# A change to a kernel

A Trainium2 kernel in Tile. Each change is traced through the code before it is run; then its result is given, and at the end why.

## The inputs

The reference program's inputs, by name, type and shape:

~~~text
L0_attn_x: float32 [4, 512, 128]
L0_attn_w_down_q: float32 [64, 128]
L0_attn_w_down_kv: float32 [64, 128]
L0_attn_w_up_q: float32 [1024, 64]
L0_attn_w_up_k: float32 [1024, 64]
L0_attn_w_up_v: float32 [1024, 64]
L0_attn_w_out: float32 [128, 1024]
L0_attn_ln_scale: float32 [128]
L0_attn_ln_bias: float32 [128]
L0_ffn_gate_w: float32 [8, 128]
L0_ffn_gate_b: float32 [8]
L0_ffn_w1: float32 [8, 128, 512]
L0_ffn_b1: float32 [8, 512]
L0_ffn_w3: float32 [8, 128, 512]
L0_ffn_b3: float32 [8, 512]
L0_ffn_w2: float32 [8, 256, 128]
L0_ffn_b2: float32 [8, 128]
L0_ffn_sw1: float32 [128, 512]
L0_ffn_sb1: float32 [512]
L0_ffn_sw3: float32 [128, 512]
L0_ffn_sb3: float32 [512]
L0_ffn_sw2: float32 [256, 128]
L0_ffn_sb2: float32 [128]
L1_attn_Wq: float32 [128, 128]
L1_attn_bq: float32 [128]
L1_attn_Wk: float32 [128, 128]
L1_attn_bk: float32 [128]
L1_attn_Wv: float32 [128, 128]
L1_attn_bv: float32 [128]
L1_attn_Wo: float32 [128, 128]
L1_attn_bo: float32 [128]
L1_attn_beta: float32 [16]
L1_ffn_router_w: float32 [8, 128]
L1_ffn_lora_down: float32 [8, 16, 128]
L1_ffn_lora_up: float32 [8, 128, 16]
L2_attn_W_q: float32 [128, 128]
L2_attn_b_q: float32 [128]
L2_attn_W_k: float32 [128, 128]
L2_attn_b_k: float32 [128]
L2_attn_W_v: float32 [128, 128]
L2_attn_b_v: float32 [128]
L2_attn_W_o: float32 [128, 128]
L2_attn_b_o: float32 [128]
L2_ffn_Wg: float32 [128, 8]
L2_ffn_W1: float32 [8, 128, 512]
L2_ffn_W2: float32 [8, 512, 128]
L3_attn_Wq: float32 [128, 128]
L3_attn_bq: float32 [128]
L3_attn_Wk: float32 [128, 128]
L3_attn_bk: float32 [128]
L3_attn_Wv: float32 [128, 128]
L3_attn_bv: float32 [128]
L3_attn_Wo: float32 [128, 128]
L3_attn_bo: float32 [128]
L3_ffn_W_r: float32 [128, 128]
L3_ffn_W_k: float32 [128, 128]
L3_ffn_W_v: float32 [128, 128]
L3_ffn_mu_r: float32 [128]
L3_ffn_mu_k: float32 [128]
~~~

## The kernel

This version passes the check below. Parts that the changes do not touch are left out, as marked.

~~~python
import math
from contextlib import ExitStack
from types import SimpleNamespace
import numpy as np
import concourse.bass as bass
import concourse.tile as tile
from concourse import mybir
from concourse._compat import with_exitstack
F32 = mybir.dt.float32
AF = mybir.ActivationFunctionType
ALU = mybir.AluOpType
AX = mybir.AxisListType
PSUM = bass.MemoryType.PSUM
P = 128
B, S, D = 4, 512, 128
NT = S // P
EPS = 1e-5
NE = 8
# ... lines 19 to 24 left out
CAP = S // NE
HID = 512
ROOM = B * S + P
def done(b):
    return (b + 1) * 2 * S // P + NE - 1
NTL = done(B - 1)
NEG = -1.0e30
WHOLE = 1.5 * 2.0**23
def shape_constants():
# ... lines 34 to 42 left out
    c["iota"] = np.broadcast_to(np.arange(NE * CAP), (P, NE * CAP))
    c["slot0"] = np.broadcast_to(CAP * np.arange(NE), (P, NE))
    c["slot01"] = np.broadcast_to((2 * CAP * np.arange(NE)[None] + CAP * np.arange(2)[:, None]).ravel(), (P, 2 * NE))
# ... lines 46 to 50 left out
    c["first"] = np.broadcast_to(NE - e, (P, NE))
# ... lines 52 to 93 left out
def laid_out(i):
# ... lines 95 to 98 left out
    w13 = [both(k).reshape(n, D, L0_I, 2).transpose(1, 0, 3, 2) for k in ("w1", "w3")]
# ... lines 100 to 105 left out
    a["w2"] = both("w2").reshape(n, 2, P, D).transpose(2, 0, 1, 3)
# ... lines 107 to 118 left out
        up.append(np.stack([w.T, swapped.T], axis=1))
# ... lines 120 to 167 left out
def tile_macaron(ctx: ExitStack, tc: tile.TileContext, a: dict, out: bass.AP):
# ... lines 169 to 174 left out
    nc.vector.tensor_reduce(top, worst, AX.X, ALU.max)
# ... lines 176 to 179 left out
    bad = look.tile([1, 1], mybir.dt.int32, tag="bad", name="bad")
# ... lines 181 to 188 left out
def program(ctx: ExitStack, tc: tile.TileContext, a: dict, out: bass.AP, worst):
# ... lines 190 to 205 left out
    def load(pool, key, shape=None, rows=None, later=None):
        src = a[key]
        shape = list(src.shape) if shape is None else shape
        t = pool.tile(shape, F32, tag="w_" + key, name="w_" + key)
# ... lines 210 to 262 left out
    def ranks(v, n):
# ... lines 264 to 272 left out
        nc.vector.tensor_reduce(rank, gt, AX.X, ALU.add)
# ... lines 274 to 281 left out
    def exps(logits, n):
        mx = tiny.tile([P, n], F32, tag="mx", name="mx")
        nc.vector.tensor_reduce(mx, logits, AX.X, ALU.max)
# ... lines 285 to 288 left out
    def to_shares(ex, n):
        sm = tiny.tile([P, n], F32, tag="sm", name="sm")
        nc.vector.tensor_reduce(sm, ex, AX.X, ALU.add)
# ... lines 292 to 301 left out
    def expert(w, work, b, e, xnT, comb):
# ... lines 303 to 309 left out
                t1 = work.tile([P, S], F32, tag="t1", name="t1", bufs=3)
# ... lines 311 to 322 left out
        for t in range(NT):
            for c in range(2):
                nc.tensor.matmul(po[:, t * P : (t + 1) * P], lhsT=h[:, c, t * P : (t + 1) * P], rhs=w["w2"][:, e, c, :], start=(c == 0), stop=(c == 1))
# ... lines 326 to 349 left out
    def by_expert(w, rooms, key):
        sorted_x, sorted_y = rooms
        I32 = mybir.dt.int32
# ... lines 353 to 356 left out
        rows = kept([P, B, 2, NT], "rows")
# ... lines 358 to 365 left out
        sent = []
        group = f"rows{key}"
        def apart(k):
            k = k.ins
            if sent:
                tc.declare_no_dep(k, group=group, reason="rows of their own")
            tc.add_to_no_dep_group(group, k)
            sent.append(k)
        def route(b, work, rows_pool=None, slow=False):
# ... lines 375 to 413 left out
            at = work.tile([P, NT, NE], F32, tag="at", name="at")
# ... lines 415 to 418 left out
            nc.vector.tensor_reduce(rows[:, b], mine, AX.X, ALU.add)
# ... lines 420 to 422 left out
            def weigh():
# ... lines 424 to 427 left out
                nc.vector.tensor_reduce(share[:, b], part, AX.X, ALU.add)
# ... lines 429 to 458 left out
        def common(b, work):
# ... lines 460 to 466 left out
                    t1 = work.tile([P, S], F32, tag="t1", name="t1", bufs=3)
# ... lines 468 to 481 left out
            for t in range(NT):
                for c in range(2):
                    nc.tensor.matmul(po[:, t * P : (t + 1) * P], lhsT=h[:, c, t * P : (t + 1) * P], rhs=w["w2"][:, NE, c, :], start=(c == 0), stop=(c == 1))
# ... lines 485 to 495 left out
        def plan(work):
# ... lines 497 to 501 left out
            for e in range(NE):
                r = nc.values_load(ibase[0:1, e : e + 1], engines=(ENG.SP,), min_val=0, max_val=ROOM * NE - P, skip_runtime_bounds_check_because="an expert's end")
# ... lines 504 to 515 left out
            first = work.tile([P, B, NE], F32, tag="first", name="first")
            nc.vector.tensor_reduce(first, low, AX.X, ALU.add)
            ahead = work.tile([P, B], F32, tag="ahead", name="ahead")
            nc.vector.tensor_reduce(ahead, made[:, :B, :], AX.X, ALU.add)
            nc.vector.tensor_tensor(first, first, ahead.unsqueeze(2).to_broadcast([P, B, NE]), ALU.add)
            lead = work.tile([P, B * NE], F32, tag="lead", name="lead")
            by = lead.rearrange("p (b e) -> p b e", b=B)
            nc.vector.tensor_tensor(by, made[:, :B, :], first, ALU.subtract)
            nc.vector.scalar_tensor_tensor(by, by, float(P), w["c_room"].unsqueeze(1).to_broadcast([P, B, NE]), ALU.mult, ALU.add)
            nc.vector.tensor_tensor(run, first, run, ALU.add)
# ... lines 526 to 534 left out
            nc.vector.tensor_reduce(who, steps, AX.X, ALU.add)
# ... lines 536 to 545 left out
            def places():
# ... lines 547 to 555 left out
                for b in range(B):
                    at = []
                    for k, table in enumerate((start, own, other)):
# ... lines 559 to 561 left out
                        nc.vector.tensor_reduce(v, mine, AX.X, ALU.add)
# ... lines 563 to 571 left out
        def tiles(work, iwho, later=()):
# ... lines 573 to 575 left out
            def fetch(u):
                xs = work.tile([P, 2, D], F32, tag="xs", name="xs", bufs=5)
                for k, i in enumerate(units[u]):
                    r = nc.values_load(iwho[0:1, 1, i : i + 1], engines=(ENG.SP,), min_val=0, max_val=ROOM * NE - P, skip_runtime_bounds_check_because="a tile's row")
                    got = nc.sync.dma_start(out=xs[:, k, :], in_=sorted_x[bass.ds(r, P), :]).ins
                    for s in sent:
# ... lines 582 to 604 left out
                nc.vector.tensor_tensor(v[:, :n], pa[:, :n, :], st[u]["t1"][:, :n], ALU.mult)
# ... lines 606 to 614 left out
            def down(u, part):
# ... lines 616 to 626 left out
                for k in range(n):
                    for c in range(2):
                        nc.tensor.matmul(py[:, k * P : (k + 1) * P], lhsT=st[u]["hT"][:, (2 * k + c) * P : (2 * k + c + 1) * P], rhs=w["w2"][:, bass.ds(st[u]["e"][k], 1), c].rearrange("p o d -> p (o d)"), start=(c == 0), stop=(c == 1))
                y = work.tile([P, 2, D], F32, tag="ys", name="ys", bufs=3)
# ... lines 631 to 661 left out
        def back(b, work, late=3):
# ... lines 663 to 666 left out
            for t in range(NT):
                for j in range(2):
                    y = work.tile([P, D], F32, tag="yg", name="yg", bufs=5)
                    nc.gpsimd.indirect_dma_start(out=y, out_offset=None, in_=sorted_y[: done(b) * P, :], in_offset=bass.IndirectOffsetOnAxis(ap=ito[:, b, j, t : t + 1], axis=0), bounds_check=done(b) * P - 1, oob_is_err=False)
                    got.append((t, j, y))
                    if len(got) > late:
# ... lines 673 to 678 left out
    def chain(*parts):
        for p in parts:
            yield from p
# ... lines 682 to 693 left out
    def l0_attn(w, work):
# ... lines 695 to 697 left out
        NP = L0_H // 2
# ... lines 699 to 702 left out
        def begin(b):
# ... lines 704 to 720 left out
            U = work.tile([P, NP, S], F32, tag="U", name="U")
# ... lines 722 to 725 left out
        def prepare(hp, cT):
# ... lines 727 to 737 left out
            for n, _ in heads_of(hp):
                nm = tiny.tile([P, NT], F32, tag="nm", name="nm", bufs=2)
                for t2 in range(NT // 2):
# ... lines 741 to 744 left out
                    nc.vector.tensor_reduce(nm[:, 2 * t2 : 2 * t2 + 2], sc, AX.X, ALU.max, negate=True)
# ... lines 746 to 754 left out
        late = []
        def attend(hp, V, U, sums):
            for n, h in heads_of(hp):
# ... lines 758 to 765 left out
                if late:
                    late.pop()()
# ... lines 768 to 777 left out
                late.append(values)
        def end(b, U, sums):
            late.pop()()
# ... lines 781 to 791 left out
        made = {0: begin(0)}
        in_turns(prepare(0, made[0][0]))
        for n, (b, hp) in enumerate(todo):
            ahead = []
            if n + 1 < len(todo):
                b1, hp1 = todo[n + 1]
                if hp1 == 0:
                    made[b1] = begin(b1)
                ahead = [prepare(hp1, made[b1][0])]
            in_turns(attend(hp, *made[b][1:]), *ahead)
            if hp == NP - 1:
                end(b, *made[b][2:])
# ... lines 804 to 853 left out
    def l0_attn_quick(w, work, head, made, first, early, late):
# ... lines 855 to 857 left out
        NP = L0_H // 2
# ... lines 859 to 875 left out
        def end(b, U, sums):
# ... lines 877 to 904 left out
        raw, qk = first
        ends, begins, side = [], [], iter(())
# ... lines 907 to 915 left out
        for n, (b, hp) in enumerate(todo):
# ... lines 917 to 922 left out
            for half in range(2):
                pTs.append(work.tile([P, 2, 2, S], F32, tag="pT", name="pT", bufs=3))
                for t in (2 * half, 2 * half + 1):
                    if t == NT - 1 and n + 1 < len(todo):
                        if n + 2 < len(todo):
                            b1, hp1 = todo[n + 2]
                            if hp1 == 0:
                                finish(chain(*begins))
# ... lines 931 to 933 left out
            if advance(ends):
                side = late(b - 1)
# ... lines 936 to 944 left out
            if advance(ends):
                side = late(b - 1)
            else:
                aside(2)
            if hp == NP - 1:
                finish(side)
                ends.append(end(b, U, sums))
# ... lines 952 to 957 left out
        finish(chain(*ends))
        return late(B - 1)
    deep = [4]
    def normed_parts(b, work, got, engine=nc.vector, bufs=None):
# ... lines 962 to 979 left out
    def lora(b, w, work):
# ... lines 981 to 994 left out
        gate = tiny.tile([P, 1], F32, tag="gate1", name="gate1", bufs=4)
        nc.vector.tensor_reduce(gate, ex[:, 0, :], AX.X, ALU.add)
# ... lines 997 to 1000 left out
        nc.scalar.activation(dT, pd, AF.Identity, scale=gate)
# ... lines 1002 to 1017 left out
    held = []
    def l1_attn(s, w, work, qkv):
# ... lines 1020 to 1038 left out
        else:
# ... lines 1040 to 1042 left out
            def add_up(m):
                nc.vector.tensor_reduce(scf[:, :, m], prs[m].rearrange("p t (h d) -> p (t h) d", d=DH), AX.X, ALU.add)
# ... lines 1045 to 1053 left out
            nc.vector.tensor_reduce(mx, scf, AX.X, ALU.max)
# ... lines 1055 to 1061 left out
            nc.vector.tensor_reduce(sm, scf, AX.X, ALU.add)
# ... lines 1063 to 1083 left out
    def l1_row(b, w, work, qkv):
        return chain(lora(b, w, work), l1_attn(b, w, work, qkv), lora(b, w, work))
    def padded_attn(n, w, work, causal):
# ... lines 1087 to 1097 left out
        def begin(b):
# ... lines 1099 to 1112 left out
        def prepare(g, xnT, got):
# ... lines 1114 to 1121 left out
            for t in range(NT):
# ... lines 1123 to 1130 left out
                for j2 in range(NJ // 2):
                    nc.vector.tensor_reduce(nm[:, t, 2 * j2 : 2 * j2 + 2, DH], sc[j2][:, :, :cols], AX.X, ALU.max, negate=True)
# ... lines 1133 to 1139 left out
        late = []
        def attend(b, g, U, qa, kT):
            pTs = [work.tile([P, 2, NT, S], F32, tag="pT", name="pT", bufs=2) for _ in range(NJ // 2)]
            for t in range(NT):
# ... lines 1144 to 1154 left out
                if t == 0 and late:
                    late.pop()()
# ... lines 1157 to 1164 left out
            late.append(values)
        def end(b, U):
            late.pop()()
# ... lines 1168 to 1182 left out
        made, ready = {0: begin(0)}, []
        in_turns(prepare(0, made[0][0], ready))
        for n, (b, g) in enumerate(todo):
            ahead, got = [], []
            if n + 1 < len(todo):
                b1, g1 = todo[n + 1]
                if g1 == 0:
                    made[b1] = begin(b1)
                ahead = [prepare(g1, made[b1][0], got)]
            in_turns(attend(b, g, made[b][1], *ready), *ahead)
            if g == NG - 1:
                end(b, made[b][1])
            ready = got
    def heads_at_once(rows, w, work, tasks, w3, late):
# ... lines 1197 to 1206 left out
        def begin(k):
# ... lines 1208 to 1268 left out
        def end(k):
# ... lines 1270 to 1282 left out
        def end_all(k):
# ... lines 1284 to 1288 left out
            xn = late().tile([P, NT, D], F32, tag="xns", name="xns", bufs=2)
            xnT = keep.tile([P, S], F32, tag=f"xnT{b}", name=f"xnT{b}")
            mixed = [late().tile([P, S], F32, tag=f"t{m}", name=f"t{m}") for m in range(2)]
            kT = late().tile([P, S], F32, tag="kT3", name="kT3")
# ... lines 1293 to 1322 left out
            for i in range(2):
                lo = max(cols[i].start, 1)
                for m in (1, 0):
                    t0 = mixed[m]
                    nc.vector.tensor_scalar(t0[:, lo : cols[i].stop], xnT[:, lo - 1 : cols[i].stop - 1], w3["nmu"][:, m : m + 1], None, ALU.mult)
                    nc.vector.scalar_tensor_tensor(t0[:, cols[i]], xnT[:, cols[i]], w3["l3_mu"][:, m : m + 1], t0[:, cols[i]], ALU.mult, ALU.add)
            xr, xk = mixed
            halves = []
            rr = late().tile([P, S], F32, tag="r3", name="r3")
            for i in range(2):
                pkr = big()
                nc.tensor.matmul(pkr[:, 0, :N], lhsT=w3["l3_wk"], rhs=xk[:, cols[i]], start=True, stop=True)
                for j, t in enumerate(tiles[i]):
                    nc.tensor.matmul(pkr[:, 1, j * P : (j + 1) * P], lhsT=xr[:, t * P : (t + 1) * P], rhs=w3["l3_wr"], start=True, stop=True)
# ... lines 1337 to 1342 left out
            for i in range(2):
                pv = spare()
                for j, t in enumerate(tiles[i]):
                    nc.tensor.matmul(pv[:, j * P : (j + 1) * P], lhsT=kT[:, t * P : (t + 1) * P], rhs=w3["l3_wv"], start=True, stop=True)
# ... lines 1347 to 1363 left out
        def add_stream(name, unit, after=(), ready=0.0, first=False):
            s = SimpleNamespace(name=name, unit=unit, after=set(after), ready=ready)
            streams.insert(0 if first else len(streams), s)
        def through_with(name, ready):
            for o in streams:
                if name in o.after:
                    o.after.discard(name)
# ... lines 1371 to 1383 left out
        def side(room):
            while room > 0:
                s = next((s for s in streams if not s.after and s.ready <= now[0]), None)
# ... lines 1387 to 1389 left out
        for name, unit, after in tasks:
            if name.startswith("begin"):
                k = int(name[5:])
                unit = begin(k)
                after = list(after) + ([f"end{k - 2}"] if k > 1 else []) + ([f"begin{k - 1}"] if k else [])
            add_stream(name, unit, after)
            if name.startswith("begin") and k < len(rows) - 1:
                add_stream(f"end{k}", end(k), [f"turn{k}.{NG - 1}"])
        todo = [(k, *s) for k in range(len(rows)) for s in steps_of(k)]
        pTs, waiting, po = {}, [], []
        i = 0
        def values():
            n = waiting.pop(0)
            k, g, parts, ends = todo[n]
# ... lines 1404 to 1407 left out
            if ends:
                U = work.tile([P, S], F32, tag="U", name="U", bufs=3)
# ... lines 1410 to 1414 left out
        while i < len(todo) or waiting or streams:
            going = i < len(todo) and todo[i][0] in made
            if going:
                busy[0] = True
                k, g, parts, ends = todo[i]
# ... lines 1420 to 1433 left out
            elif not going:
                busy[0] = False
                able = [s for s in streams if not s.after]
                s = next((s for s in able if s.ready <= now[0]), None)
                if s is None:
                    s = min(able, key=lambda s: s.ready)
# ... lines 1440 to 1449 left out
    def l2_gates(sh, m, n, gt):
        pick = tiny.tile([P, n, NE], F32, tag="pick", name="pick", bufs=1)
        nc.vector.scalar_tensor_tensor(pick, sh, 0.5, m, ALU.mult, ALU.mult)
        nc.vector.tensor_reduce(gt, pick, AX.X, ALU.add)
# ... lines 1454 to 1461 left out
        nc.tensor.matmul(before, lhsT=w["c_before"], rhs=m, start=True, stop=False)
        nc.tensor.matmul(before[:, 1:, :], lhsT=w["c_ones"], rhs=sofar, start=False, stop=True)
    def l2_slots(before, m, n, first, none):
        pos = tiny.tile([P, n, NE], F32, tag="pos", name="pos", bufs=1)
        nc.vector.tensor_tensor(pos, before, m, ALU.mult)
        place = tiny.tile([P, n], F32, tag="place", name="place", bufs=2)
        nc.vector.tensor_reduce(place, pos, AX.X, ALU.add)
        slot = tiny.tile([P, n], F32, tag="slot", name="slot", bufs=2)
        k = first.shape[1]
        split = lambda v: v.rearrange("p (i t) e -> p i t e", i=k)
        at = tiny.tile([P, n, NE], F32, tag="at2", name="at2", bufs=1)
        nc.vector.tensor_tensor(split(at), split(m), first.unsqueeze(2).to_broadcast([P, k, n // k, NE]), ALU.mult)
        nc.vector.tensor_reduce(slot, at, AX.X, ALU.add)
        nc.vector.tensor_tensor(slot, slot, place, ALU.add)
        nc.vector.tensor_scalar(place, place, float(CAP), float(none), ALU.is_ge, ALU.mult)
        nc.vector.tensor_tensor(slot, slot, place, ALU.add)
        return slot
    def l2_ffn(w, work, rows):
        routes, rest = l2_parts(w, work, rows)
        return chain(together(*routes) if len(rows) == 2 else chain(*routes), rest)
    def l2_parts(w, work, rows):
        NP = NE // 2
        NH = HID // P
        nr = len(rows)
        Xe = work.tile([P, NE, nr, CAP], F32, tag="Xe", name="Xe")
        gates = [work.tile([P, NT], F32, tag=f"gate{i}", name=f"gate{i}") for i in range(nr)]
        sent = [work.tile([P, NP, S], F32, tag=f"sent{i}", name=f"sent{i}") for i in range(nr)]
        def route(i, b):
            got = []
            yield from normed_parts(b, work, got, nc.scalar, 2)
            xn, xnT = got
            lg = tiny.tile([P, NT, NE], F32, tag="lg", name="lg", bufs=2)
            l2_shares(xnT, w, lg)
            sh = exps(lg, NT)
            yield
            to_shares(sh, NT)
            m = chosen(sh, NT, 1)
            l2_gates(sh, m, NT, gates[i])
            pp = one()
            before = pp[:, : NT * NE].rearrange("p (t e) -> p t e", t=NT)
            l2_counts(before, m, l2_sofar(m, 1)[:, 0], w)
            slot = l2_slots(before, m, NT, w["c_slot0"].unsqueeze(1), 2 * NE * CAP)
            px = one()
            ds = []
            for t in range(NT):
                d = work.tile([P, NE * CAP], F32, tag="disp", name="disp", bufs=8)
                nc.vector.tensor_scalar(d, w["c_iota"], slot[:, t : t + 1], None, ALU.is_equal)
                nc.tensor.matmul(px, lhsT=xn[:, t, :], rhs=d, start=(t == 0), stop=(t == NT - 1))
                ds.append(d)
            nc.scalar.copy(Xe[:, :, i, :], px.rearrange("p (e c) -> p e c", e=NE))
            for q in range(NP):
                pt = one()
                for t in range(NT):
                    nc.tensor.transpose(pt[:, t * P : (t + 1) * P], ds[t][:, q * P : (q + 1) * P], ident)
                nc.scalar.copy(sent[i][:, q, :], pt)
                yield
        def rest():
            EO = work.tile([P, NP, nr, D], F32, tag="EO", name="EO")
            per = 512 // (nr * CAP)
            for q in range(NP):
                hs = []
                for e in (2 * q, 2 * q + 1):
                    h = work.tile([P, NH, nr, CAP], F32, tag="h2", name="h2", bufs=3)
                    for c0 in range(0, NH, per):
                        ph = one()
                        for m in range(per):
                            c = c0 + m
                            nc.tensor.matmul(ph[:, m * nr * CAP : (m + 1) * nr * CAP], lhsT=w["l2_w1"][:, e, c * P : (c + 1) * P], rhs=Xe[:, e].rearrange("p b c -> p (b c)"), start=True, stop=True)
                        nc.scalar.activation(h[:, c0 : c0 + per].rearrange("p m b c -> p (m b c)"), ph, AF.Gelu_apprx_tanh)
                    hs.append(h)
                    yield
                po = one()
                for m in range(2):
                    for i in range(nr):
                        for c in range(NH):
                            nc.tensor.matmul(po[64 * m : 64 * m + 64, i * D : (i + 1) * D], lhsT=hs[m][:, c, i, :], rhs=w["l2_w2"][:, 2 * q + m, c, :], start=(c == 0), stop=(c == NH - 1))
                nc.vector.tensor_copy(EO[:, q].rearrange("p b d -> p (b d)"), po[:, : nr * D])
                yield
            for i, b in enumerate(rows):
                po = one()
                for t in range(NT):
                    for q in range(NP):
                        nc.tensor.matmul(po[:, t * P : (t + 1) * P], lhsT=sent[i][:, q, t * P : (t + 1) * P], rhs=EO[:, q, i, :], start=(q == 0), stop=(q == NP - 1))
                for t in range(NT):
# ... lines 1546 to 1555 stand in the diff
        nr = len(rows)
        n = nr * NT
        none = nr * NE * CAP
        tag = lambda s: f"{s}_{nr}"
        lg = work.tile([P, n, NE], F32, tag=tag("lg"), name="lg2")
        gates.append(work.tile([P, n], F32, tag=tag("gate"), name="gate2", bufs=2))
        islot.append(work.tile([P, n], mybir.dt.int32, tag=tag("islot"), name="islot", bufs=2))
        gates, islot = gates[0], islot[0]
        xns = [keep.tile([P, NT, D], F32, tag="xn", name="xns", bufs=3) if nr == 1 else work.tile([P, NT, D], F32, tag=tag("xns"), name="xns", bufs=2) for _ in range(nr)]
        for b, xn in zip(rows, xns):
            finish(layernorm_parts(x[b], xn))
            yield 0.0, 5.0, 3.7
        xnTs = []
        for b, xn in zip(rows, xns):
            xnT = keep.tile([P, S], F32, tag=f"xnT{b}", name=f"xnT{b}")
            nc.scalar.copy(xnT, transposed(xn))
            xnTs.append(xnT)
            yield 0.5, 0.9, 0.0
        for i in range(nr):
            l2_shares(xnTs[i], w, lg[:, i * NT : (i + 1) * NT, :])
            if i < nr - 1:
                yield 0.9, 0.0, 0.2
        sh = to_shares(exps(lg, n), n)
        best = tiny.tile([P, n], F32, tag="best", name="best", bufs=1)
        nc.vector.tensor_reduce(best, sh, AX.X, ALU.max)
        nc.vector.tensor_scalar(gates, best, 0.5, None, ALU.mult)
        order = tiny.tile([P, n, NE], F32, tag="order", name="order", bufs=1)
        nc.vector.tensor_tensor(order, sh, wide(best, n), ALU.is_equal)
        nc.vector.tensor_tensor(order, order, w["c_first"].unsqueeze(1).to_broadcast([P, n, NE]), ALU.mult)
        nc.vector.tensor_reduce(best, order, AX.X, ALU.max)
        m = work.tile([P, n, NE], F32, tag=tag("chosen"), name="chosen2")
        nc.vector.tensor_tensor(m, order, wide(best, n), ALU.is_equal)
        sofar = l2_sofar(m, nr)
        yield 0.9, 5.0, 3.0
        pp = one()
        before = pp[:, : n * NE].rearrange("p (t e) -> p t e", t=n)
        for i in range(nr):
            r = slice(i * NT, (i + 1) * NT)
            l2_counts(before[:, r, :], m[:, r, :], sofar[:, i], w)
        first = w["c_slot01"].rearrange("p (i e) -> p i e", i=2) if nr == 2 else w["c_slot0"].unsqueeze(1)
        slot = l2_slots(before, m, n, first, 4 * none)
        nc.vector.tensor_tensor(slot, slot, w["c_spare"] if nr == 2 else w["c_spare0"], ALU.min)
        nc.vector.tensor_copy(islot, slot)
        yield 0.9, 2.5, 1.6
        for i in range(nr):
            for t in range(NT):
                k = nc.gpsimd.indirect_dma_start(out=xs[:, :], out_offset=bass.IndirectOffsetOnAxis(ap=islot[:, i * NT + t : i * NT + t + 1], axis=0), in_=xns[i][:, t, :], in_offset=None, bounds_check=2 * none - 1, oob_is_err=False).ins
                if sent:
                    tc.declare_no_dep(k, group=key, reason="slots of their own")
                tc.add_to_no_dep_group(key, k)
# ... lines 1606 to 1612 stand in the diff
        nr = len(rows)
# ... lines 1614 to 1626 stand in the diff
            for j in range(4):
                nc.tensor.transpose(pt[:, j * P : (j + 1) * P], X[:, 4 * q + j, :], ident)
            nc.vector.tensor_copy(flat[:, 512 * q : 512 * q + 512], pt)
# ... lines 1630 to 1636 stand in the diff
                ph = spare().rearrange("p (j c m) -> p j c m", j=2, c=NH)
            for j in range(2):
                for c in range(NH):
                    nc.tensor.matmul(ph[:, j, c, :], lhsT=w["l2_w1"][:, 2 * q + j, c * P : (c + 1) * P], rhs=XT[:, 2 * q + j, :], start=True, stop=True)
            nc.vector.tensor_copy(h, ph)
            hs.append(h)
            yield 1.8, 0.0 if q < NE // 2 - 1 else 2.0, 0.6 * nr
        for h in hs:
            nc.scalar.activation(h, h, AF.Gelu_apprx_tanh)
        yield 0.0, 2.5 + 2.0 * nr, 0.0
        if nr == 2:
            for q in range(2):
                y = work.tile([P, 4, D], F32, tag=tag("y"), name="y", bufs=2)
                for j2 in range(2):
                    py = spare()
                    for j in range(2):
                        e = 4 * q + 2 * j2 + j
                        for c in range(NH):
                            nc.tensor.matmul(py[:, j * D : (j + 1) * D], lhsT=hs[e // 2][:, e % 2, c, :], rhs=w["l2_w2"][:, e, c, :], start=(c == 0), stop=(c == NH - 1))
                    nc.vector.tensor_copy(y[:, 2 * j2 : 2 * j2 + 2, :], py[:, : 2 * D].rearrange("p (e d) -> p e d", e=2))
                    if j2:
# ... lines 1658 to 1664 stand in the diff
                    for c in range(NH):
                        for j in range(2):
                            nc.tensor.matmul(py[64 * j : 64 * j + 64, q * D : (q + 1) * D], lhsT=hs[2 * q2 + q][:, j, c, :], rhs=w["l2_w2"][:, 4 * q2 + 2 * q + j, c, :], start=(c == 0), stop=(c == NH - 1), tile_position=(0, 64 * j))
                nc.vector.tensor_copy(y[:, 2 * q2 : 2 * q2 + 2, :], py[:, : 2 * D].rearrange("p (q d) -> p q d", q=2))
# ... lines 1669 to 1674 stand in the diff
            v = x[rows[i]][:, t, :]
# ... lines 1676 to 1682 stand in the diff
                    add()
                yield 0.0, 1.1, 0.3
        while late:
            add()
        yield 0.0, 2.0, 0.7
    def l3_others(w, pool):
        nmu = pool.tile([P, 2], F32, tag="nmu", name="nmu")
        nc.vector.tensor_scalar(nmu, w["l3_mu"], -1.0, 1.0, ALU.mult, ALU.add)
        w["nmu"] = nmu
    def l3_ffn(b, w, get, last):
        work = get()
        mu, nmu = w["l3_mu"], w["nmu"]
        xn = work.tile([P, NT, D], F32, tag="xns", name="xns", bufs=2)
        finish(layernorm_parts(x[b], xn))
        yield 0.0, 5.0, 3.7
        xnT = keep.tile([P, S], F32, tag=f"xnT{b}", name=f"xnT{b}")
        nc.scalar.copy(xnT, transposed(xn))
        mixed = []
        for m in (1, 0):
            t0 = work.tile([P, S], F32, tag=f"t{m}", name=f"t{m}")
            nc.vector.memset(t0[:, 0:1], 0.0)
            nc.vector.tensor_scalar(t0[:, 1:], xnT[:, : S - 1], nmu[:, m : m + 1], None, ALU.mult)
            nc.vector.scalar_tensor_tensor(t0, xnT, mu[:, m : m + 1], t0, ALU.mult, ALU.add)
            mixed.append(t0)
        xk, xr = mixed
        yield 0.5, 3.2, 2.3
        pk = spare()
        nc.tensor.matmul(pk, lhsT=w["l3_wk"], rhs=xk, start=True, stop=True)
        kT = work.tile([P, S], F32, tag="kT3", name="kT3")
        nc.scalar.activation(kT, pk, AF.Relu)
        nc.vector.tensor_tensor(kT, kT, kT, ALU.mult)
        yield 0.9, 1.1, 0.3
        pr = spare()
        for t in range(NT):
            nc.tensor.matmul(pr[:, t * P : (t + 1) * P], lhsT=xr[:, t * P : (t + 1) * P], rhs=w["l3_wr"], start=True, stop=True)
        r = work.tile([P, S], F32, tag="r3", name="r3")
        nc.scalar.activation(r, pr, AF.Tanh, scale=0.5)
        yield 0.9, 1.1, 0.3
        pv = spare()
        for t in range(NT):
            nc.tensor.matmul(pv[:, t * P : (t + 1) * P], lhsT=kT[:, t * P : (t + 1) * P], rhs=w["l3_wv"], start=True, stop=True)
        nc.vector.scalar_tensor_tensor(r, r, 1.0, pv, ALU.add, ALU.mult)
        nc.vector.scalar_tensor_tensor(x[b], quads(r), 0.25, x[b], ALU.mult, ALU.add)
        if last:
            nc.sync.dma_start(out=out[b * S : (b + 1) * S, :].rearrange("(t p) d -> p t d", p=P), in_=x[b])
        yield 0.9, 1.8, 1.4
    def loads(pool, keys, bcast=(), later=None):
        w = {k: load(pool, k, later=later) for k in keys}
        for k in bcast:
            w[k] = load(pool, k, [P, a[k].shape[1]], rows=P, later=later)
        return w
    def l1_weights(pool):
        w1 = loads(pool, ["router_w", "lora_down", "lora_up", "c_own", "l1_wqkv", "l1_wo"], ["l1_bqkv", "l1_bo", "l1_beta"])
        l1_scaled(w1, pool)
        return w1
    def sub(f, w, *args):
        with tc.tile_pool(name="work", bufs=1, reuse_waits="tile") as work:
            f(w, work, *args)
    attn_keys = ["w_down", "w_up_qk", "w_out", "ln_scale", "ln_bias", "c_rope"]
    with tc.tile_pool(name="w0", bufs=1, reuse_waits="tile") as wp:
        if worst is None:
            w0 = loads(wp, ["gate_w", "w13", "b1", "b3", "w2", "b2", "c_ones"] + attn_keys, ["gate_b"])
            wv = wp.tile([P, L0_H * L0_DH], F32, tag="w_up_v", name="w_up_v")
            nc.sync.dma_start(out=wv[64:128, :], in_=a["w_up_v"])
            nc.sync.dma_start(out=wv[:L0_H, :], in_=a["c_pair"])
            w0["w_up_v"] = w0["c_pair"] = wv
            sub(l0_ffn, w0)
            sub(l0_attn, w0)
            sub(l0_ffn, w0)
        else:
            w0 = loads(wp, ["gate_w", "c_before", "c_ones", "c_room"], ["gate_b"])
            behind, later = [], []
            head = tc.alloc_tile_pool(name="attn", bufs=1, reuse_waits="tile")
            w0.update(loads(head, [k for k in attn_keys if k != "w_up_qk"] + ["c_pick0", "c_spread0"], later=behind))
            w0["w_up_qk"] = head.tile([P, L0_H * L0_DH], F32, tag="w_up_qk", name="w_up_qk")
            behind.append((w0["w_up_qk"], a["w_up_qk"][:, 0, :]))
            w0.update(loads(wp, ["w13", "bs", "w2", "b2_wide"], later=later))
            later += behind
            dram = ctx.enter_context(tc.tile_pool(name="rooms", bufs=1, space=bass.MemoryType.DRAM))
            rooms = [dram.tile([r, D], F32, tag=t, name=t) for t, r in (("sorted_x", ROOM * NE), ("sorted_y", NTL * P))]
            pair_rooms = [[dram.tile([4 * S, D], F32, tag=t, name=t) for t in (f"pair_x{i}", f"pair_y{i}")] for i in range(2)]
            row_rooms = [[dram.tile([2 * S, D], F32, tag=t, name=t) for t in (f"row_x{b}", f"row_y{b}")] for b in range(B)]
            with tc.tile_pool(name="work", bufs=1, reuse_waits="tile") as work:
# ... lines 1766 to 1773 left out
                mix = by_expert(w0, rooms, 1)
                routes = [mix.route(b, wp, work if b == B - 1 else None) for b in range(B)]
                shared = [mix.common(b, work) for b in range(B)]
                fold = mix.fold()
                rest = chain(fold, *shared)
# ... lines 1779 to 1784 left out
                finish(chain(*routes))
                iwho, places = mix.plan(work)
# ... lines 1787 to 1796 left out
                first, second = chain(places, mix.back(0, wp), l0_begin(0, w0, head, made, 1), projected()), mix.back(1, wp)
                for _ in mix.tiles(work, iwho, later[3:]):
                    if not mix.ready(0):
                        step(places)
                    elif next(first, first) is first and mix.ready(1):
                        step(second)
                values_to_outputs(w0, pairs)
                finish(chain(first, second))
                zeros = work.tile([P, D], F32, tag="zeros", name="zeros")
                nc.gpsimd.memset(zeros, 0.0)
                for px, py in pair_rooms:
                    for e in range(NE):
                        nc.sync.dma_start(out=px[e * P : (e + 1) * P, :], in_=zeros)
                        nc.sync.dma_start(out=py[2 * S + e * P : 2 * S + (e + 1) * P, :], in_=zeros)
                for px, py in row_rooms:
                    for e in range(NT):
                        nc.sync.dma_start(out=px[e * P : (e + 1) * P, :], in_=zeros)
                        nc.sync.dma_start(out=py[S + e * P : S + (e + 1) * P, :], in_=zeros)
            mix2 = by_expert(w0, rooms, 2)
            with tc.tile_pool(name="work", bufs=1, reuse_waits="tile") as work:
                with tc.manual_schedule(engines={mybir.EngineType.PE}):
                    rest = l0_attn_quick(w0, work, head, made, pair01, [iter(())] + [mix.back(b, wp) for b in range(2, B)], lambda b: mix2.route(b, wp, slow=(b < B - 1)))
            head.release()
            right = [tc.alloc_tile_pool(name=n, bufs=k, side="right", reuse_waits="tile") for n, k in (("tiny2", 4), ("w1", 1))]
            w1 = l1_weights(right[1])
            with tc.tile_pool(name="work", bufs=1, reuse_waits="tile") as work:
                w0.update(loads(work, ["c_place", "c_stride"]))
                with tc.tile_pool(name="common", bufs=1, side="right", reuse_waits="tile") as cw:
                    shared = [mix2.common(b, cw) for b in range(B)]
                    in_turns(rest, chain(*shared[:3]))
                    iwho, places = mix2.plan(work)
                    finish(shared[3])
                smalls.append(right[0])
                right.append(tc.alloc_tile_pool(name="l1", bufs=1, side="right", reuse_waits="tile"))
                deep[0] = 3
                qkv = [None] * B
                l1 = [chain(mix2.back(b, right[2]), l1_row(b, w1, right[2], qkv)) for b in range(B)]
                live = list(range(B))
                for _ in mix2.tiles(work, iwho):
                    step(places)
                    for b in live[:3]:
                        if mix2.ready(b) and next(l1[b], live) is live:
                            live.remove(b)
    with tc.tile_pool(name="w13", bufs=1, reuse_waits="tile") as wp:
        if worst is None:
            smalls.append(ctx.enter_context(tc.tile_pool(name="tiny2", bufs=4, side="right")))
        behind = []
        w2 = loads(wp, ["c_ones", "c_before", "l2_wg", "c_slot0", "c_slot01", "c_spare", "c_spare0", "c_first"], later=behind)
        w2.update(loads(wp, ["l2_w1", "l2_w2"], later=behind))
        wa = loads(wp, ["c_sel", "c_back"] if worst is None else ["c_turn", "c_tri"], later=behind)
        if worst is None:
            wa.update(loads(wp, ["c_mask_qk", "c_mask_kq"], later=behind))
        s = "" if worst is None else "s"
        for n in ("l2", "l3"):
            wa.update(loads(wp, [f"{n}_{k}" for k in ("wq" + s, "wk" + s, "wv", "wo" + s, "bq" + s, "bk" + s)], [f"{n}_bv", f"{n}_bo"], later=behind))
        w3 = loads(wp, ["l3_mu"], later=behind)
        for k in "rkv":
            w3["l3_w" + k] = load(wp, "l3f_w" + k, later=behind)
        for t, src in behind:
            nc.sync.dma_start(out=t, in_=src)
        l3_others(w3, wp)
        if worst is None:
            def rows_of_l1(w, work):
                w1, qkv = l1_weights(work), [None] * B
                finish(chain(*[l1_row(b, w1, work, qkv) for b in range(B)]))
            sub(rows_of_l1, None)
        if worst is None:
            for n, causal in (("l2", True), ("l3", False)):
                def mixture(w, work):
                    w["c_iota"] = load(work, "c_iota")
                    finish(l2_ffn(w, work, range(B)))
                sub(mixture, w2)
                if not causal:
                    sub(lambda w, work: finish(chain(*[l3_ffn(b, w, lambda: work, False) for b in range(B)])), w3)
                sub(lambda w, work: padded_attn(n, w, work, causal), wa)
            sub(lambda w, work: finish(chain(*[l3_ffn(b, w, lambda: work, True) for b in range(B)])), w3)
        else:
            rows = [(n, b, causal) for n, causal in (("l2", True), ("l3", False)) for b in range(B)]
            with tc.tile_pool(name="work", bufs=1, reuse_waits="tile") as work:
                pools = []
                def late():
                    return pools[0]
                def change():
                    for p in reversed(right[1:]):
                        p.release()
# ... lines 1882 to 1900 stand in the diff
                late().release()
            right[0].release()
def kernel(**inputs):
    import concourse.bacc as _bacc
    from concourse.bass_utils import run_bass_kernel_spmd as _run
    nc = _bacc.Bacc("TRN2", target_bir_lowering=False, num_devices=1)
    arrays, args = {}, {}
    for name, v in laid_out({k: np.asarray(v) for k, v in inputs.items()}).items():
        arrays[f"in_{name}"] = v
        args[name] = nc.dram_tensor(f"in_{name}", v.shape, mybir.dt.from_np(v.dtype), kind="ExternalInput").ap()
    out = nc.dram_tensor("out", (B * S, D), F32, kind="ExternalOutput").ap()
    with tile.TileContext(nc) as tc:
        tile_macaron(tc, args, out)
    r = _run(nc, [arrays], core_ids=[0])
    return r.results[0]["out"].reshape(B, S, D)
~~~

## The check

Each version is built for the chip and then run in the instruction-level simulator with its race detector on. The run must end, and the outputs must be finite and agree with the reference within bounds. A version can fail by a data race, a semaphore race, a deadlock, NaN or inf, wrong values, a read of memory that it has not written, or a refusal by the build. The simulator fills memory that was never written with NaN and refuses most reads of bytes that still belong to an earlier tile. Tile gives a tile its slot at its first write; tiles of one tag take their slots in the order in which the code first writes them, while other ready work may be reordered; a deadlock over slots is found when the kernel is built.

## Change 1, to the kernel above

~~~diff
--- before.py
+++ after.py
@@ -1546,10 +1546,10 @@
                     nc.vector.scalar_tensor_tensor(x[b][:, t, :], po[:, t * P : (t + 1) * P], gates[i][:, t : t + 1], x[b][:, t, :], ALU.mult, ALU.add)
                 yield
         return [route(i, b) for i, b in enumerate(rows)], rest()
-    def l2_mixed(w, get, rows, rooms, key):
+    def l2_mixed(w, get, rows, rooms, key, bufs):
         sent = []
         gates, islot = [], []
-        return l2_sent(w, get, rows, rooms, key, sent, gates, islot), l2_taken(w, get, rows, rooms, sent, gates, islot)
+        return l2_sent(w, get, rows, rooms, key, sent, gates, islot), l2_taken(w, get, rows, rooms, sent, bufs), l2_added(get, rows, rooms, gates, islot)
     def l2_sent(w, get, rows, rooms, key, sent, gates, islot):
         work = get()
         xs, ys = rooms
@@ -1606,7 +1606,7 @@
                 sent.append(k)
                 if t % 2:
                     yield 0.0, 2.1, 0.0
-    def l2_taken(w, get, rows, rooms, sent, gates, islot):
+    def l2_taken(w, get, rows, rooms, sent, bufs):
         work = get()
         xs, ys = rooms
         NH = HID // P
@@ -1614,13 +1614,12 @@
         none = nr * NE * CAP
         nq = none // P
         tag = lambda s: f"{s}_{nr}"
-        gates, islot = gates[0], islot[0]
-        X = work.tile([P, nq, D], F32, tag=tag("X"), name="X", bufs=2)
+        X = work.tile([P, nq, D], F32, tag=tag("X"), name="X", bufs=2 * bufs)
         ld = nc.sync.dma_start(out=X, in_=xs[:none, :].rearrange("(q p) d -> p q d", p=P)).ins
         for k in sent:
             tc.add_manual_dep(ld, k.name, mybir.DependencyInfo(mybir.DependencyClass.Sync, mybir.DependencyReason.DATA), reason="all tokens' slots")
         yield 0.0, 5.0, 0.0
-        XT = work.tile([P, NE, nr * CAP], F32, tag=tag("X"), name="XT", bufs=2)
+        XT = work.tile([P, NE, nr * CAP], F32, tag=tag("X"), name="XT", bufs=2 * bufs)
         flat = XT.rearrange("p e c -> p (e c)")
         for q in range(nr):
             pt = spare()
@@ -1630,7 +1629,7 @@
             yield 0.5, 1.0, 0.7
         hs = []
         for q in range(NE // 2):
-            h = work.tile([P, 2, NH, nr * CAP], F32, tag=tag("hr"), name="hr", bufs=NE // 2)
+            h = work.tile([P, 2, NH, nr * CAP], F32, tag=tag("hr"), name="hr", bufs=bufs * NE // 2)
             if nr == 2:
                 ph = big().rearrange("p j (c m) -> p j c m", c=NH)
             else:
@@ -1658,7 +1657,7 @@
                         nc.sync.dma_start(out=ys[4 * q * P : (4 * q + 4) * P, :].rearrange("(e p) d -> p e d", p=P), in_=y)
                     yield 1.8, 0.0 if j2 == 0 or q == 0 else 5.0, 0.5
         else:
-            y = work.tile([P, NE // 2, D], F32, tag=tag("X"), name="y", bufs=2)
+            y = work.tile([P, NE // 2, D], F32, tag=tag("X"), name="y", bufs=2 * bufs)
             for q2 in range(2):
                 py = spare()
                 for q in range(2):
@@ -1669,6 +1668,12 @@
                 if q2:
                     nc.sync.dma_start(out=ys[:none, :].rearrange("(q p) d -> p q d", p=P), in_=y)
                 yield 1.8, 5.0 if q2 else 0.0, 0.5
+    def l2_added(get, rows, rooms, gates, islot):
+        work = get()
+        ys = rooms[1]
+        nr = len(rows)
+        none = nr * NE * CAP
+        gates, islot = gates[0], islot[0]
         late = []
         def add():
             i, t, y = late.pop(0)
@@ -1676,7 +1681,7 @@
             tc.keep_in_program_order(nc.vector.scalar_tensor_tensor(v, y, gates[:, i * NT + t : i * NT + t + 1], v, ALU.mult, ALU.add))
         for i in range(nr):
             for t in range(NT):
-                y = work.tile([P, D], F32, tag=tag("yg"), name="yg", bufs=4)
+                y = work.tile([P, D], F32, tag=f"yg_{nr}", name="yg", bufs=4)
                 nc.gpsimd.indirect_dma_start(out=y, out_offset=None, in_=ys[:, :], in_offset=bass.IndirectOffsetOnAxis(ap=islot[:, i * NT + t : i * NT + t + 1], axis=0), bounds_check=2 * none - 1, oob_is_err=False)
                 late.append((i, t, y))
                 if len(late) > 2:
@@ -1882,19 +1887,22 @@
                     pools.append(tc.alloc_tile_pool(name="late", bufs=1, side="right", reuse_waits="tile"))
                     yield 0.0, 0.0, 0.0
                 tasks = []
+                def mixture(n, b, after):
+                    first = n < B
+                    send, take, add = l2_mixed(w2, (lambda: work) if first else late, (b,), row_rooms[b], f"slots{n}", 1 if first else 2)
+                    tasks.append((f"send{n}", send, [after] + ([] if first else ["change"]) + ([f"send{n - 1}"] if n else [])))
+                    k = n - 1 if first else n - 2
+                    tasks.append((f"take{n}", take, [f"send{n}"] + ([f"take{k}"] if k >= 0 else [])))
+                    tasks.append((f"mix{n}", add, [f"take{n}"]))
                 for b in range(B):
                     tasks.append((f"first{b}", l1[b] if b in live else iter(()), ["first0"] if b == 3 else []))
-                    send, take = l2_mixed(w2, lambda: work, (b,), row_rooms[b], f"slots{b}")
-                    tasks.append((f"send{b}", send, [f"first{b}"] + ([f"send{b - 1}"] if b else [])))
-                    tasks.append((f"mix{b}", take, [f"send{b}"] + ([f"mix{b - 1}"] if b else [])))
+                    mixture(b, b, f"first{b}")
                     tasks.append((f"begin{b}", None, [f"mix{b}"]))
                 tasks.append(("change", change(), [f"first{b}" for b in range(B)]))
-                for i in range(2):
-                    ends = [f"end{2 * i}", f"end{2 * i + 1}"]
-                    tasks.append((f"mixes{i}", chain(*l2_mixed(w2, late, (2 * i, 2 * i + 1), pair_rooms[i], f"slots01{i}")), ends + ["change"] + (["mixes0"] if i else [])))
-                    for b in (2 * i, 2 * i + 1):
-                        tasks.append((f"channels{b}", l3_ffn(b, w3, late, False), [f"mixes{i}"] + ([f"channels{b - 1}"] if b else [])))
-                        tasks.append((f"begin{B + b}", None, [f"channels{b}"]))
+                for b in range(B):
+                    mixture(B + b, b, f"end{b}")
+                    tasks.append((f"channels{b}", l3_ffn(b, w3, late, False), [f"mix{B + b}", "change"] + ([f"channels{b - 1}"] if b else [])))
+                    tasks.append((f"begin{B + b}", None, [f"channels{b}"]))
                 tasks += [(f"channels{B + b}", l3_ffn(b, w3, late, True), [f"end{B + b}", f"channels{B + b - 1}"]) for b in range(B - 1)]
                 with tc.manual_schedule(engines={mybir.EngineType.PE}):
                     heads_at_once(rows, wa, work, tasks, w3, late)
~~~

### Trace

1. Hunks in order.
- `l2_mixed` takes `bufs` and returns three generators: send, take, add.
- `l2_taken` loses `gates, islot`. Tag `X_1` gets `bufs=2 * bufs` for X, XT and y, and tag `hr_1` gets `bufs * NE // 2`.
- `l2_added` is new and holds the gathers from `ys` and the adds into `x`. Its tag is written `f"yg_{nr}"`.
- The task list builds send, take and mix for n = 0..7. For n >= 4 it uses pool `late()` and `row_rooms[b]` a second time. `pair_rooms` is zeroed but no longer used.

2. Names. `l2_added` reads `ys = rooms[1]`, `nr`, `none`, `gates[0]`, `islot[0]`, `x`, `rows` and `work`, all bound before use. `tag` is gone there and the tile line no longer calls it. `l2_taken` still defines `nr`, `none`, `nq`, `tag`. All three are generators, so `gates[0]` is evaluated at the first step of mix{n}. That step comes after take{n}, which comes after send{n}, where `gates.append` runs. `get()` for n >= 4 runs in send after `"change"`, which appends to `pools`. In `mixture`, `late` is the program's function; the list `late` in `l2_added` is local to that generator.

3. Stream graph.
- n=0: send0 after first0; take0 after send0; mix0 after take0.
- n=3: take3 after send3 and take2.
- n=4: k=2, so take4 waits on send4 and take2. n=5 gives take3, n=6 take4, n=7 take5.
- Every named predecessor exists as a task. `end{b}` is added for k < 7, and of the end streams send7 needs only end3.
- channels{b} waits for mix{4+b}, and begin{4+b} for channels{b}. begin4 also needs end2, and end2 needs only turns of row 2.

There is no cycle of streams.

4. Can values go wrong because `row_rooms[b]` is used twice? `none = 1 * 8 * 64 = 512`, and a room has `2 * S = 1024` rows, so `bounds_check=1023` fits. On the second use, `xs[:512]` may hold first-mixture rows in slots that the new routing leaves empty. Those bytes are written and finite. Each slot is a column of XT and stays separate through both matmuls, since the contractions run over D and HID. An output of an unused slot is gathered by no token. Overflowing tokens are clipped by `c_spare0`, whose table is left out but whose use is the same for any one-row call. `ys[S:2S]` was zeroed, and the only writer is `ys[:none, :]`, so the spare half is still zero.

5. Is the second use ordered after the first in DRAM? Accesses are traced in the order mix{b}, begin{b}, turns, end{b}, send{4+b}: begin{b} names mix{b}, and send{4+b} names end{b}. So the new scatter into `xs` follows the old `ld`, and the new write of `ys` follows the old gathers. Both are accesses to pool tiles, whose hazards Tile records.

The group key is `slots{n}`, so slots0 and slots4 are different groups and the exemption does not span them. The first scatter of slots4 has `sent` empty and carries its ordinary dependencies. Could the later three lose their dependency on the old `ld`? `declare_no_dep` names only their own group, so the printed call drops only edges within it. `ld` has explicit Sync edges to all four scatters, so the read waits for every one.

6. Slots of `X_1`, with bufs 2 in `work` and 4 in `late`. In the first half takes are serial: X0 and XT0 are live, then y0 takes X0's slot after the transposes, and X1 takes the next freed one. In the second half take5 may overlap take4, giving X4, X5, XT4, XT5 as four live tiles. y4 is first written after all up-projections of take 4 are emitted, and X4's transposes precede it, so a slot frees without any later instruction. X6 comes only after take4 is exhausted. XT6 may wait for y4's DMA out, which is already emitted and needs only y4 and the older gathers of `ys`. No slot waits on a later PE instruction.

7. Slots of `hr_1`: four per take. In `late` eight serve two takes. take6's h tiles need those of take4 or take5. take4's matmuls are all emitted before take6 starts, so its four tiles are free for take6.

8. Slots of `yg_1`: 4. Mixes 4 and 5 may interleave, each holding two or three tiles. Trip a0, b0, a1, b1, a2: the fifth gather waits for a0's release, while a0's add is emitted after it. Is that a cycle? The add reads a0, the gates and x only. It runs on VectorE, needs no later gather, and comes first among the adds kept in order. Other ready work may pass the blocked gather, so it closes.

9. Slots of `gate_1` and `islot_1`: 2 each. Can send6 write gates before mix4's reads are emitted? If take4's matmuls came after send6's `l2_counts` in the fixed PE order, it would be a cycle: gates of 6 wait for mix4, `best` is rewritten after that, `m` follows, and so PE stalls. send6 needs send5 and end2. The stream list places take4 and mix4 ahead of send5 and send6, and `next(...)` picks the first one that is ready. take4's PE steps fill about 20 units of declared delay. send5 and send6 up to its counts need more than that, even if end2 is already done. The order of take4 behind send6, which would lock, looks unlikely. The clock in `side` is partly left out, so this stays a small risk.

10. PSUM across interleaved takes. Each `spare()` tile of the one-row path is filled and copied out in the same step, before the next `yield`: pt, ph and py alike. No PSUM tile is held while another take asks for one. The 64-column output with `tile_position=(0, 64 * j)` is an unchanged instruction.

The two halves j share a bank at different partitions, 0-63 and 64-127. The Trainium skill's page on PSUM makes a zero region one bank by the quadrants written, so the start flag of one half leaves the other alone. For a fixed j, q=1 starts only after q=0 has finished its chain over c.

11. Space. In `late`, `hr_2` was 4 x 4 KiB and `hr_1` is 8 x 2 KiB; `X_2` was 2 x 4 KiB and `X_1` is 4 x 2 KiB. `y_2` and `xns_2` vanish, and `xn` goes to an existing `keep` tag with three slots. The total shrinks.

`xn` in `keep` is shared by serial sends; its readers (transposes, scatters) are emitted before the send ends. `xnT{b}` is rewritten at send{4+b}, after end{b}, as step 5 orders.

12. Weighing. No fault is certain. The riskiest new access is the second scatter and reload of `row_rooms[b]`; it is closed by `send{n}` taking `end{b}` as predecessor, the fresh key `f"slots{n}"` and the Sync edges on `ld`. The leftover risk is a slot deadlock on `gate_1`, which the stream order makes unlikely. The forecast is a pass.

Verdict before the run: it passes the check (chance of passing: 80 in 100).

### Result

The version deadlocked.

~~~text
DeadlockException: Deadlock detected!
Tile t1_10489 (needed by I-10490, InstMemset from kernel.py::1708) is waiting for a slot of tag 't1' (without tag= or offset=, a tile's tag is its name) of pool 'late' (bufs=1); all of that tag's slots are held by t1_10115.
Tile t0_10493 (needed by I-10494, InstMemset from kernel.py::1708) is waiting for a slot of tag 't0' (without tag= or offset=, a tile's tag is its name) of pool 'late' (bufs=1); all of that tag's slots are held by t0_10119.
Tile gate2_9737 (needed by I-9970, InstTensorScalarPtr from kernel.py::1581) is waiting for a slot of tag 'gate_1' of pool 'late' (bufs=2); all of that tag's slots are held by gate2_8993, gate2_9403.
If the tiles on a line above must be live at the same time, raise bufs= for their tag or give some of them another tag.
  line 1920, in kernel: with tile.TileContext(nc) as tc:
~~~

## Trying a fix

Step 9 found it: `gate2_9737` is a third `gate_1` tile; `gate2_8993` and `gate2_9403` wait for adds behind stalled PE work. The `t0`/`t1` waits likely follow. `bufs=2` no longer covers separate sends; `islot_1` shares that lifetime, and each pool has four mixtures.

~~~diff
--- before.py
+++ after.py
@@ -1559,6 +1559,6 @@
         tag = lambda s: f"{s}_{nr}"
         lg = work.tile([P, n, NE], F32, tag=tag("lg"), name="lg2")
-        gates.append(work.tile([P, n], F32, tag=tag("gate"), name="gate2", bufs=2))
-        islot.append(work.tile([P, n], mybir.dt.int32, tag=tag("islot"), name="islot", bufs=2))
+        gates.append(work.tile([P, n], F32, tag=tag("gate"), name="gate2", bufs=4))
+        islot.append(work.tile([P, n], mybir.dt.int32, tag=tag("islot"), name="islot", bufs=4))
         gates, islot = gates[0], islot[0]
         xns = [keep.tile([P, NT, D], F32, tag="xn", name="xns", bufs=3) if nr == 1 else work.tile([P, NT, D], F32, tag=tag("xns"), name="xns", bufs=2) for _ in range(nr)]
~~~

Four slots give every mixture of a pool its own gates and indices, so no send waits for an earlier mix and the cycle through the fixed PE order is gone. Each new tile holds 16 bytes per partition before padding, two more per tag and pool. The remaining risk is a second slot wait, perhaps on `xn` in `keep`, whose other users are left out. A pass is likely. Chance of passing: 80 in 100.

The patched version passed the check.

The pass bears out that two slots of `gate_1` in `late` were too few. It does not single out the PE link, which is inferred and rests in part on left-out lines of `side`. Nor does it single out the extra slots in `work` or those of `islot_1`, which the message does not name. `islot_1` is first written after `gate_1` and last read by the gathers, ahead of the last add, so its lifetime is shorter than the try says. Nothing was run on a chip. The patch cures the fault with the overlap kept, at the price of small tiles. "no send waits for an earlier mix" holds for slots only: `send4` follows `mix0` through `end0`. Making each later send name `mix{n - 2}` should serve too, for less overlap; it was not run.

## Why change 1 failed

The message gives the first half of the rule: a tile waits for a free slot of its tag. The other half is that a slot frees only after the last use of its tile. Under a fixed order on one engine, such a wait must not depend on work that stands behind it.

Before the change, `chain(*l2_mixed(...))` made send and take of a pair one stream, with `mixes1` after `mixes0`. Pool `late` then saw two calls over two slots. Pool `work` already had four calls over two slots in separate streams, and that version passed, so the count alone does not make a deadlock.

On a chip. The build stops while the instructions are being ordered, so no program exists and nothing reaches a chip.

The trace in hindsight. Step 9 went wrong. It asked the right question and described the PE cycle, then dismissed it as "this stays a small risk". It compared declared delays and took the result for an order. The printed test is `s.ready <= now[0]`, so a delay only sets the earliest time at which a stream may be picked. It does not promise that take4 has issued its matmuls before send6 issues its counts.

The printed task line shows that nothing enforces the bound: `[after] + ([] if first else ["change"]) + ([f"send{n - 1}"] if n else [])` names no mix, against `bufs=2` and four calls in `late`.

The declared delays recount to 17.5 for a one-row take and to 28.5 for send5 plus send6 up to its counts. The comparison held but decided nothing. Step 12's claim that the stream order makes the lock unlikely falls with it. The patched version needs no such claim, since each of the four calls in a pool has its own slots.

To carry over. When a chained stream is split so that its producers may run ahead of its consumers, count the calls that can be open at once against each tag's `bufs`. Where they exceed it, check that no wait for a slot depends on work that stands behind it in a fixed order, and rest that order on a dependency or on the order actually issued, not on a sum of scheduling delays.
